# A change to a kernel

A Trainium2 kernel in raw Bass. Each change is traced through the code before it is run; then its result is given, and at the end why.

## The inputs

From the reference program:

~~~python
kernel_name = 'mk_recurrent_d1_jaxref_r8_f52d35'
~~~

The reference program's inputs, by name, type and shape:

~~~text
L0_attn_hidden_states: float32 [2, 1024, 512]
L0_attn_in_proj_w: float32 [512, 2048]
L0_attn_conv_w: float32 [1024, 4]
L0_attn_conv_b: float32 [1024]
L0_attn_x_proj_w: float32 [64, 1024]
L0_attn_dt_proj_w: float32 [1024, 32]
L0_attn_dt_bias: float32 [1024]
L0_attn_A_log: float32 [1024, 16]
L0_attn_D_param: float32 [1024]
L0_attn_out_proj_w: float32 [512, 1024]
L0_attn_dt_ln_w: float32 [32]
L0_attn_B_ln_w: float32 [16]
L0_attn_C_ln_w: float32 [16]
L0_ffn_gate_q: int32 [1376, 512]
L0_ffn_gate_scale: float32 [1376]
L0_ffn_gate_A: float32 [512, 32]
L0_ffn_gate_B: float32 [32, 1376]
L0_ffn_up_q: int32 [1376, 512]
L0_ffn_up_scale: float32 [1376]
L0_ffn_up_A: float32 [512, 32]
L0_ffn_up_B: float32 [32, 1376]
L0_ffn_down_q: int32 [512, 1376]
L0_ffn_down_scale: float32 [512]
L0_ffn_down_A: float32 [1376, 32]
L0_ffn_down_B: float32 [32, 512]
~~~

## The kernel

This version passes the check below. Parts that the changes do not touch are left out, as marked.

~~~python
from contextlib import ExitStack
import numpy as np
import concourse.bass as bass
from concourse import mybir
F32 = mybir.dt.float32
I32 = mybir.dt.int32
ALU = mybir.AluOpType
ACT = mybir.ActivationFunctionType
AX = mybir.AxisListType
P = 128
NB, L, H = 2, 1024, 512
D, NS, R, KC = 1024, 16, 32, 4
E = R + 2 * NS
I = 1376
IT = 12
IM = 116
HK, DB, TB = H // P, D // P, L // P
HALVES, DH = 2, DB // 2
CH = L // HALVES
JD = CH // P
LN_EPS, RMS_EPS = 1e-5, 1e-6
# ... lines 22 to 45 stand in the diff
        def sb(name, shape, dt=F32):
            return ctx.enter_context(nc.sbuf_tensor(name, shape, dt))
        def sem(name):
# ... lines 49 to 54 stand in the diff
        dt = sb("dt", [P, DH, L])
        dtx = sb("dtx", [P, DH, L])
        yT = sb("yT", [P, TB, DH * P])
        hb = sb("hb", [P, 2 * DH, L])
        ub = sb("ub", [P, 2, L])
        bn = sb("bn", [P, 2, L])
        hid = sb("hid", [P, IT, CH])
        w_dn = sb("w_dn", [P, IT, H])
        w_ts = sb("w_ts", [P, 2, 2 * HK * IM])
        th = sb("th", [P, 2, CH])
        ident = sb("ident", [P, P])
        cc = sb("cc", [P, DB, NCC])
# ... lines 67 to 73 left out
        tmp = hb
        wx = hb[:, DH, 0:DB * E].rearrange("p (k e) -> p k e", e=E)
        ssT = hb[0:E, DH + 1, :]
        wdt = hb[0:R, DH + 2, 0:D]
        sq = hb[:, DH + 3, 0:TB * E].rearrange("p (a e) -> p a e", e=E)
        xt = dt[:, :, :].rearrange("p i (s c) -> p (i s) c", c=H)
        gt = dtx[:, :, :].rearrange("p i (s c) -> p (i s) c", c=H)
        hid_flat = hid[:, :, :].rearrange("p a c -> p (a c)")
# ... lines 82 to 91 left out
        w_is = w_ts[:, :, 0:HK * P].rearrange("p t (k j) -> p t k j", k=HK)
        hc = cc[:, :, CW:CB + 1]
        negA = cc[:, :, AL:AL + NS]
        psA = ctx.enter_context(nc.psum_tensor("psA", [P, 2, L], F32))
        psT = ctx.enter_context(nc.psum_tensor("psT", [P, 2, 512], F32))
        psM = ctx.enter_context(nc.psum_tensor("psM", [P, 2, 512], F32))
# ... lines 98 to 108 left out
        s_wst = [sem("s_wst0"), sem("s_wst1")]
# ... lines 110 to 119 left out
        s_tfd = sem("s_Td_full")
        s_af = sem("s_A_free")
        s_mf = sem("s_M_free")
        s_w = [sem("s_w0"), sem("s_w1")]
        s_wp = sem("s_wp")
# ... lines 125 to 140 left out
        s_dtr = sem("s_dtr")
        s_abs = sem("s_abs")
        s_e = sem("s_e")
        s_e1 = sem("s_e1")
        s_ln = sem("s_ln")
        s_nd = sem("s_nd")
        s_rl = sem("s_rl")
        s_dt = sem("s_dt")
        s_dtx = sem("s_dtx")
        s_yz = sem("s_yz")
        s_B = [sem("s_B0"), sem("s_B1")]
        s_u = sem("s_u")
        s_a = sem("s_a")
        s_scan = sem("s_scan")
# ... lines 155 to 165 stand in the diff
        s_sp = sem("s_sp")
        s_o = sem("s_o")
        s_out = sem("s_out")
        CREDITS = {
            "vector": [(s_tdve, 2), (s_af, 2), (s_mf, 2), (s_deq, 2), (s_lrr, 3), (s_xc, 2), (s_scan, 2), (s_y, 1), (s_ybr, 1)],
# ... lines 171 to 177 stand in the diff
        def t_group(b, h, n, tb):
            return b * T_DVE + h * (NS * TB) + n * TB + tb
        def a_use(b, j):
            return b * A_USES + j
        def w_use(b, off):
# ... lines 183 to 198 stand in the diff
            return psM[:, 1, :] if use % 3 == 0 else psT[:, use % 3 - 1, :]
        def b_loads(b, h, pair):
            return b * (16 * HALVES * NS // 2) + (16 * (h * NS // 2 + 1)) + pair * 16
        def give_credits(engine, name):
            for s, n in CREDITS[name]:
                engine.sem_inc(s, n)
        def after_wait(engine):
            engine.sem_inc(s_past, 1)
        block = ctx.enter_context(nc.Block())
        @block.sync
        def _(sp):
# ... lines 210 to 212 left out
            def load_small():
                sp.dma_start(wx, w_x).then_inc(s_wx, 16)
                sp.dma_start(wdt, w_dt).then_inc(s_wdt, 16)
            def load_w_in(b, m):
                sp.wait_ge(s_wp, w_use(b, m) + 1)
                sp.dma_start(w_is[:, m % 2, :, :], w_in[m]).then_inc(s_w[m % 2], 16)
            def load_q(it):
# ... lines 220 to 223 left out
                else:
                    sp.dma_start(qs[0:IM, t, 0:H], dn_q[it - IT]).then_inc(s_q[t], 16)
# ... lines 226 to 229 left out
            sp.dma_start(scales[:, 0:2 * IT * IM], gu_s.to_broadcast([P, 2 * IT * IM])).then_inc(s_fc, 16)
            sp.dma_start(scales[:, 2 * IT * IM:], dn_s.to_broadcast([P, H])).then_inc(s_fc, 16)
# ... lines 232 to 239 left out
            for b in range(NB):
                for m in range(DB):
                    if m + 2 < DB:
                        load_w_in(b, m + 2)
                    if b == 0:
                        for it in range(PT * m + 2, min(PT * m + PT + 2, 2 * IT)):
                            load_q(it)
                sp.wait_ge(s_tact, t_use(b, TB + 2) + 2)
                sp.dma_start(ss_rows[b], ssT).then_inc(s_bst, 16)
                sp.wait_ge(s_bst, 16 * b + 16)
                after_wait(sp)
                for h in range(HALVES):
# ... lines 252 to 308 stand in the diff
                    load_small()
                    sp.wait_ge(s_yb, blk(b, HALVES, 0))
                    load_x(b + 1)
                    load_w_in(b + 1, 0)
                    load_w_in(b + 1, 1)
                with sp.Fori(0, TB) as tb:
                    sp.wait_ge(s_o, b * TB + tb + 1)
                    sp.dma_start(out[b, bass.ts(tb, P), :], xt[:, tb, :]).then_inc(s_out, 16)
            sp.wait_ge(s_out, NB * TB * 16 + 16)
        @block.gpsimd
        def _(pool):
# ... lines 320 to 324 left out
            def layer_norm(b):
                pool.wait_ge(s_nm, b + 1)
                after_wait(pool)
                for tb in range(TB):
                    pool.tensor_scalar(yT[:, tb, :], yT[:, tb, :], rs[:, tb:tb + 1], nm[:, tb:tb + 1],
                                       ALU.mult, ALU.add).then_inc(s_xn, 1)
            layer_norm(0)
            for b in range(NB):
                for h in range(HALVES):
                    for i in range(DH):
                        k = blk(b, h, i)
                        pool.wait_ge(s_dt, k + 1)
                        pool.tensor_tensor(dtx[:, i, :], dt[:, i, :], xc[:, h * DH + i, :],
                                           ALU.mult).then_inc(s_dtx, 1)
                        if (h == 0 and i == 0) or (h > 0 and i == DH - 1):
                            pool.wait_ge(s_tfa, t_use(b, TB))
                            if h:
                                pool.wait_ge(s_yb, blk(b, h, 0))
                            after_wait(pool)
                            pool.memset(yT[:, :, :], 0.0).then_inc(s_yz, 1)
                    pool.wait_ge(s_dtx, blk(b, h, DH))
# ... lines 346 to 365 left out
        def _(act):
            give_credits(act, "scalar")
            def layer_norm(b):
                act.wait_ge(s_mv, b * TB + TB)
                act.activation(rs[:, :], mv[:, :, 1], ACT.Sqrt, bias=LN_EPS).then_inc(s_std, 1)
                for tb in range(TB):
                    act.wait_ge(s_tfa, t_use(b, tb) + 1)
                    act.activation(xnT[:, :, tb * P:(tb + 1) * P],
                                   psT[:, tb % 2, :].rearrange("p (k t) -> p k t", k=HK),
                                   ACT.Copy).then_inc(s_tact, 1)
            act.wait_ge(s_const, 32)
            act.activation(negA, negA, ACT.Exp).then_inc(s_negA, 1)
            layer_norm(0)
            for b in range(NB):
                def start_conv(m):
                    act.wait_ge(s_wp, w_use(b, m) + 3)
                    act.wait_ge(s_xc, b * DB + m + 1)
                    act.activation(tmp[:, m % 2, :], psA[:, m % 2, :], ACT.Identity,
                                   bias=hc[:, m, KC:KC + 1], scale=hc[:, m, KC - 1:KC]).then_inc(s_acc, 1)
                act.wait_ge(s_prep, 2)
                act.wait_ge(s_y, b * DB + 1)
                start_conv(0)
                for m in range(DB):
                    if m + 1 < DB:
                        start_conv(m + 1)
                    act.wait_ge(s_af, a_use(b, m) + 3)
                    act.activation(tmp[:, 2 + m % 2, :], tmp[:, m % 2, :], ACT.Tanh).then_inc(s_thc, 1)
                    if b == 0:
                        for it in range(PT * m, min(PT * (m + 1), IT)):
                            act.wait_ge(s_lrr, 2 * it + 5)
                            act.dma_start(w_gu[it], wf[:, it % 2, :]).then_inc(s_wst[it % 2], 16)
                v = psM[:, 0, :].rearrange("p (a e) -> p a e", e=E)
                act.wait_ge(s_xp, b + 1)
                act.activation(sq, v, ACT.Square).then_inc(s_sq, 1)
                act.activation(ssm[:, :, :], v, ACT.Copy).then_inc(s_xpr, 1)
                act.wait_ge(s_ms, 2 * b + 2)
                act.activation(ms[:, :, 0:1], ms[:, :, 0:1], ACT.Sqrt, bias=RMS_EPS, scale=1.0 / R).then_inc(s_rms, 1)
                act.activation(ms[:, :, 1:3], ms[:, :, 1:3], ACT.Sqrt, bias=RMS_EPS, scale=1.0 / NS).then_inc(s_rms, 1)
# ... lines 404 to 481 stand in the diff
            def layer_norm(b, tb):
                pe.wait_ge(s_xn, b * TB + tb + 1)
                pe.wait_ge(s_tact, t_use(b, tb) + 1)
                for k in range(HK):
                    mm = pe.transpose(psT[:, tb % 2, k * P:(k + 1) * P], yT[:, tb, k * P:(k + 1) * P], ident[:, :])
                mm.then_inc(s_tfa, 1)
            def in_proj(t, dst):
                for c in range(2):
                    for k in range(HK):
                        mm = pe.matmul(psA[:, dst, c * 512:(c + 1) * 512], w_is[:, t, k, :],
                                       xnT[:, k, c * 512:(c + 1) * 512], start=(k == 0), stop=(k == HK - 1))
                return mm
            def low_rank(it):
                if it < IT:
                    for gu in range(2):
                        use = 2 * it + gu
                        pe.wait_ge(s_lrr, use + 1)
                        at = (it * 2 + gu) * IM
                        for k in range(HK):
                            mm = pe.matmul(lr_bank(use)[:, k * IM:(k + 1) * IM],
                                           at_gu[:, gu * H + k * P:gu * H + (k + 1) * P], b_gu[:, at:at + IM],
                                           start=True, stop=True)
                        mm.then_inc(s_lr, 1)
                else:
# ... lines 506 to 508 left out
                    pe.matmul(lr_bank(use)[0:IM, :], at_dn[:, at:at + IM], b_dn, start=True, stop=True).then_inc(s_lr, 1)
# ... lines 510 to 512 left out
            for b in range(NB):
                pe.wait_ge(s_tact, t_use(b, TB) + 2)
                def x_part(m):
                    pe.wait_ge(s_w[m % 2], landed(b, m))
                    pe.wait_ge(s_af, a_use(b, m) + 1)
                    in_proj(m % 2, m % 2).then_inc(s_wp, 1)
                def x_proj(k):
                    pe.wait_ge(s_xc, b * DB + k + 3)
                    for tb in range(TB):
                        mm = pe.matmul(psM[:, 0, tb * E:(tb + 1) * E], xc[:, k, tb * P:(tb + 1) * P], wx[:, k, :],
# ... lines 523 to 528 left out
                pe.wait_ge(s_mf, b * M_USES + 2)
                for m in range(DB):
                    if m + 1 < DB:
# ... lines 532 to 537 left out
                x_proj(DB - 1).then_inc(s_xp, 1)
# ... lines 539 to 541 left out
                for t in range(2):
                    pe.wait_ge(s_tact, t_use(b, TB + t) + 1)
                    after_wait(pe)
                    for a in range(TB // 2):
                        mm = pe.transpose(psT[0:E, t, a * P:(a + 1) * P], ssm[:, t * TB // 2 + a, :], ident[:, :])
                    mm.then_inc(s_tfa, 1)
                pe.wait_ge(s_tact, t_use(b, TB + 2) + 2)
                for h in range(HALVES + 1):
                    def dt_proj(i):
                        if i == 0:
                            pe.wait_ge(s_wdt, b * 48 + 16 + 32 * h)
# ... lines 553 to 578 stand in the diff
                            if h:
                                pe.wait_ge(s_ybr, blk(b, h, 0) + 1)
                        pe.wait_ge(s_tdve, t_group(b, h, n, tb) + 1)
                        for i in range(DH):
                            mm = pe.transpose(psT[:, tb % 2, i * P:(i + 1) * P],
                                              hb[:, t * DH + i, tb * P:(tb + 1) * P], ident[:, :])
                        mm.then_inc(s_tfd, 1)
                    def gate_up(n, t, q, land):
                        gu = q // 2
                        if q == 0:
                            pe.wait_ge(s_w[t], land)
                        if q % 2 == 0:
                            pe.wait_ge(s_mf, m_half(b, h, 2 * n + gu) + 1)
                        for k in range(2 * (q % 2), 2 * (q % 2) + 2):
                            at = (gu * HK + k) * IM
                            mm = pe.matmul(psM[0:IM, gu, :], w_ts[:, t, at:at + IM],
# ... lines 595 to 635 stand in the diff
                    if b + 1 < NB and tb >= TB // 2:
                        layer_norm(b + 1, 2 * tb - TB)
# ... lines 638 to 643 stand in the diff
        @block.vector
        def _(dve):
            give_credits(dve, "vector")
            def stt(out, in0, scalar, in1, op0, op1):
                return dve.scalar_tensor_tensor(out=out, in0=in0, scalar=scalar, in1=in1, op0=op0, op1=op1)
            psT_row = psT[:, :, :].rearrange("p a c -> p (a c)")
# ... lines 650 to 656 left out
            def scale_shift(b):
# ... lines 658 to 660 left out
                stt(nm[:, :], mv[:, :, 0], -1.0, rs[:, :], ALU.mult, ALU.mult).then_inc(s_nm, 1)
            def ffn_weights(it):
                t = it % 2
                dve.wait_ge(s_q[t], 16 * (it // 2) + 16)
                if it < IT:
                    dve.wait_ge(s_wst[t], 16 * (it // 2) + 16)
                    for gu in range(2):
                        sl = slice(gu * HK * IM, (gu + 1) * HK * IM)
                        at = (2 * it + gu) * IM
                        scale = scales[:, at:at + IM].rearrange("p (k i) -> p k i", k=1).to_broadcast([P, HK, IM])
# ... lines 671 to 674 left out
                    for gu in range(2):
# ... lines 676 to 678 left out
                        stt(w, lr_bank(use)[:, 0:HK * IM], LR_SCALE, w, ALU.mult, ALU.add).then_inc(s_lrr, 1)
# ... lines 680 to 696 left out
            for b in range(NB):
                def conv(m, t):
                    dve.wait_ge(s_acc, b * DB + m + 1)
                    for k in range(KC - 2, -1, -1):
                        lag = KC - 1 - k
                        if k < KC - 2:
                            dve.wait_ge(s_tap, b * (2 * DB) + 2 * m + lag - 1)
                        ins = stt(tmp[:, t, lag:L], psA[:, t, 0:L - lag], hc[:, m, k:k + 1], tmp[:, t, lag:L],
                                  ALU.mult, ALU.add)
                        ins.then_inc(s_tap if k else s_af, 1)
                def conv_silu(m, t):
                    dve.wait_ge(s_thc, b * DB + m + 1)
                    stt(xc[:, m, :], tmp[:, 2 + t, :], 1.0, tmp[:, t, :], ALU.add, ALU.mult).then_inc(s_xc, 1)
                for m in range(DB):
# ... lines 711 to 718 left out
                dve.tensor_reduce(ms[:, :, 0:1], sq[:, :, 0:R], AX.X, ALU.add).then_inc(s_ms, 1)
                dve.tensor_reduce(ms[:, :, 1:3], sq[:, :, R:E].rearrange("p a (g n) -> p a g n", g=2), AX.X,
                                  ALU.add).then_inc(s_ms, 1)
# ... lines 722 to 725 left out
                for g, (lo, hi) in enumerate([(0, R), (R, R + NS), (R + NS, E)]):
                    dve.tensor_tensor(ssm[:, :, lo:hi], ssm[:, :, lo:hi],
                                      ms[:, :, g:g + 1].to_broadcast([P, TB, hi - lo]), ALU.mult).then_inc(s_sn1, 1)
                dve.wait_ge(s_sn1, 3 * b + 3)
                dve.tensor_tensor(ssm[:, :, :], ssm[:, :, :],
                                  lnw[:, :].rearrange("p (a e) -> p a e", a=1).to_broadcast([P, TB, E]), ALU.mult
                                  ).then_inc(s_sn, 1)
                for h in range(HALVES + 1):
                    def softplus(i):
# ... lines 735 to 757 stand in the diff
                        dve.tensor_tensor_scan(hb[:, t * DH + i, :], psA[:, i % 2, :], ub[:, i % 2, :], 0.0,
                                               ALU.mult, ALU.add).then_inc(s_scan, 1)
                    def add_y(n, tb, first):
                        dve.wait_ge(s_tfd, t_group(b, h, n, tb) + 1)
                        if not first:
                            dve.wait_ge(s_tdve, t_group(b, h, n - 1, tb) + 3)
# ... lines 764 to 817 stand in the diff
                    stt(gt[:, tb, :], psM[:, tb % 2, :], 0.5, gt[:, tb, :], ALU.mult, ALU.mult).then_inc(s_mf, 1)
                    if b + 1 < NB and tb == 0:
                        statistics(b + 1)
                    if b + 1 < NB and tb == 1:
                        scale_shift(b + 1)
def kernel(**inputs):
# ... lines 824 to 827 left out
    def pad(a, axis):
        width = [(0, 0)] * a.ndim
        width[axis] = (0, IT * IM - I)
        return np.pad(a, width)
    def per_channel(a):
        return a.reshape(DB, P, -1).transpose(1, 0, 2)
    def ffn_in(q):
        return pad(q, 0).reshape(IT, IM, HK, P).transpose(0, 3, 2, 1)
    A, F = "L0_attn_", "L0_ffn_"
    gu = ("gate", "up")
    data = {
        "x": arr(A + "hidden_states"),
        "w_in": arr(A + "in_proj_w").reshape(HK, P, 2 * DB, P).transpose(2, 1, 0, 3),
# ... lines 841 to 856 left out
    args = [nc.dram_tensor(n, a.shape, mybir.dt.from_np(a.dtype), kind="ExternalInput").ap() for n, a in data.items()]
    args.append(nc.dram_tensor("out_dram", (NB, L, H), F32, kind="ExternalOutput").ap())
# ... lines 859 to 861 left out
~~~

## The check

Each version is built for the chip and then run in the instruction-level simulator with its race detector on. The run must end, and the outputs must be finite and agree with the reference within bounds. A version can fail by a data race, a semaphore race, a deadlock, NaN or inf, wrong values, a read of memory that it has not written, or a refusal by the build. The simulator fills memory that was never written with NaN and refuses most reads of bytes that still belong to an earlier tile.

## Change 1, to the kernel above

~~~diff
--- before.py
+++ after.py
@@ -22,24 +22,34 @@
 Q_ZERO, Q_STEP, LR_SCALE = 7.5, 0.005, 0.02
 CW, CB, DTB, DP, AL = 0, KC, KC + 1, KC + 2, KC + 3
 NCC = AL + NS
-FILL = 4
-MIX = [("z", 0), ("z", 1), ("g", 0), ("z", 2), ("g", 1), ("z", 3), ("g", 2), ("g", 3)]
-W_USES = 2 * DB + HALVES * IT
-FILL_AT = [[[], [0], [1], [2]], [[], [0], [1], [2]]]
-def w_z(h, i):
-    return DB + IT + MIX.index(("z", i)) if h == 0 else W_USES - DH + i
-def w_g(h, n):
-    if h == 0:
-        return DB + n
-    return DB + IT + (MIX.index(("g", n)) if n < FILL else DH + n)
+W_HALF = IT + DH
+W_USES = DB + HALVES * W_HALF
+FILL = 2
+LATE = IT - FILL
+STEPS = [("z", i, s) for i in range(DH) for s in range(2 * HK)] + [("d", j, s) for j in range(CH // P)
+                                                                  for s in range(IT)]
+QUARTERS = 4 * (NS - LATE)
+def steps_of(p):
+    return STEPS[len(STEPS) * p // QUARTERS:len(STEPS) * (p + 1) // QUARTERS]
+def ends(p):
+    done = []
+    for kind, i, s in steps_of(p):
+        if kind == "z" and s % HK == HK - 1:
+            done.append(("z", i, s // HK))
+        if kind == "d" and s == IT - 1:
+            done.append(("d", i, 0))
+    return done
+SP_LATE = ([("B", LATE), ("Z", 0), ("B", LATE + 1), ("Z", 1), ("B", LATE + 2), ("z", 0, 0), ("Z", 2), ("z", 0, 1),
+            ("B", LATE + 3), ("z", 1, 0), ("Z", 3), ("z", 1, 1), ("z", 2, 0), ("B", LATE + 4), ("z", 2, 1),
+            ("z", 3, 0), ("B", LATE + 5), ("z", 3, 1), ("d", 0, 0), ("d", 1, 0), ("back",), ("d", 2, 0), ("d", 3, 0)])
 T_ACT = TB + 2
 T_DVE = HALVES * NS * TB
 LR_USES = 3 * IT
 PT = 3
-A_USES = 2 * DB
-M_HALF = 2 * IT + JD
+A_USES = DB
+M_HALF = 2 * IT + 2 * DH + JD
+TH_HALF = DH + JD // 2
 M_USES = HALVES * M_HALF + TB
-DOWN = IT - FILL
 def build(nc, x, w_in, chan, w_x, w_dt, ln_w, w_out, gu_q, gu_s, gu_at, gu_b, dn_q, dn_s, dn_at, dn_b, out):
     ctx = ExitStack()
     with ctx:
@@ -49,6 +59,7 @@
             return ctx.enter_context(nc.semaphore(name))
         w_gu = nc.dram_tensor("w_gu_scratch", [IT, P, 2 * HK * IM], F32).ap()
         ss_rows = nc.dram_tensor("ss_rows_scratch", [NB, E, L], F32).ap()
+        z_rows = nc.dram_tensor("z_scratch", [NB, DB, P, L], F32).ap()
         g_rows = nc.dram_tensor("g_scratch", [NB, L, H], F32).ap()
         xnT = sb("xnT", [P, HK, L])
         xc = sb("xc", [P, DB, L])
@@ -155,11 +166,11 @@
         s_fg = sem("s_fg")
         s_fd = sem("s_fd")
         s_th = sem("s_th")
-        s_gst = [sem("s_gst0"), sem("s_gst1")]
+        s_ths = [sem("s_ths0"), sem("s_ths1")]
         s_yb = sem("s_yb")
         s_ybr = sem("s_ybr")
         s_zv = sem("s_zv")
-        s_thz = sem("s_thz")
+        s_zl = sem("s_zl")
         s_y = sem("s_y")
         s_wo = sem("s_wo")
         s_xg = sem("s_xg")
@@ -171,7 +182,7 @@
             "scalar": [(s_tact, 2), (s_wst[0], 16), (s_wst[1], 16)],
             "tensor": [(s_wp, 2)],
             "gpsimd": [(s_u, 8)],
-            "sync": [(s_gst[0], 16), (s_gst[1], 16), (s_out, 16)],
+            "sync": [(s_ths[0], 16), (s_ths[1], 16), (s_out, 16)],
         }
         def t_use(b, j):
             return b * T_ACT + j
@@ -183,16 +194,22 @@
             return b * W_USES + off
         def landed(b, off):
             return b * (8 * W_USES) + 16 * (off // 2 + 1)
+        def w_half(h, n):
+            return DB + h * W_HALF + n
         def m_half(b, h, j):
             return b * M_USES + h * M_HALF + j
         def unit(b, h, n, i):
             return b * (HALVES * NS * DH) + h * NS * DH + n * DH + i
-        def ffn(b, h, n):
-            return b * (HALVES * IT) + h * IT + n
+        def fg_use(b, h, n):
+            return b * (HALVES * W_HALF) + h * W_HALF + n
+        def m_late(b, h, kind, i, c):
+            return m_half(b, h, 2 * IT + (2 * i + c if kind == "z" else 2 * DH + i))
+        def th_done(b, h, kind, i, c):
+            return (b * HALVES + h) * (IT + 2 * DH + JD) + IT + (2 * i + c if kind == "z" else 2 * DH + i) + 1
+        def th_stored(b, h, n):
+            return 16 * ((b * HALVES + h) * TH_HALF + n + 2)
         def soft_tmp(i):
-            return (2, 3) if i % 2 == 0 else (DH, DH + 3)
-        def dt_buf(h, i):
-            return i % 2 if h == 0 else 0
+            return (hb[:, DH, :], hb[:, DH + 3, :]) if i % 2 == 0 else (ub[:, 0, :], ub[:, 1, :])
         def blk(b, h, i):
             return b * DB + h * DH + i
         def lr_bank(use):
@@ -252,57 +269,55 @@
                     def load_b(n, t):
                         sp.wait_ge(s_u, unit(b, h, n, 0) + 4)
                         sp.dma_start(bn[:, t, :], ss_rows[b, bass.ds(n + R, 1), :].to_broadcast([P, L])).then_inc(s_B[t], 16)
-                    def load_g(n, off):
+                    def load_g(n, off, t):
                         sp.wait_ge(s_wp, w_use(b, off) + 1)
                         sp.dma_start(w_ts[:, t, :], w_gu[n]).then_inc(s_w[t], 16)
-                    def load_z(hz, i):
-                        off = w_z(hz, i)
+                    def load_z(i):
+                        off = w_half(h, IT + i)
                         sp.wait_ge(s_wp, w_use(b, off) + 1)
-                        sp.dma_start(w_is[:, off % 2, :, :], w_in[DB + hz * DH + i]).then_inc(s_w[off % 2], 16)
-                    def store_gate(j):
-                        sp.wait_ge(s_mf, m_half(b, h, 2 * IT + j) + 3)
-                        sp.dma_start(g_rows[b, (h * JD + j) * P:(h * JD + j + 1) * P, :], th[:, j % 2, :]
-                                     ).then_inc(s_gst[j % 2], 16)
-                    if h == 0:
-                        if b == 0:
-                            for t in range(2):
-                                sp.wait_ge(s_wst[t], 16 + 16 * IT // 2)
-                            after_wait(sp)
-                        for n in range(FILL):
-                            t = w_g(h, n) % 2
-                            load_g(n, w_g(h, n))
-                    with sp.Fori(0, DOWN // 2) as g:
+                        sp.dma_start(w_is[:, off % 2, :, :], w_in[DB + h * DH + i]).then_inc(s_w[off % 2], 16)
+                    def store(kind, i, c):
+                        t = c if kind == "z" else i % 2
+                        sp.wait_ge(s_mf, m_late(b, h, kind, i, c) + 3)
+                        if kind == "z":
+                            place = z_rows[b, h * DH + i, :, c * CH:(c + 1) * CH]
+                        else:
+                            place = g_rows[b, (h * JD + i) * P:(h * JD + i + 1) * P, :]
+                        sp.dma_start(place, th[:, t, :]).then_inc(s_ths[t], 16)
+                    if b == 0 and h == 0:
+                        for t in range(2):
+                            sp.wait_ge(s_wst[t], 16 + 16 * IT // 2)
+                        after_wait(sp)
+                    for n in range(FILL):
+                        load_g(n, w_half(h, n), n % 2)
+                    with sp.Fori(0, LATE // 2) as g:
                         for t in range(2):
                             load_b(2 * g + t, t)
-                            load_g(2 * g + (FILL + t), 2 * g + (w_g(h, FILL) + t))
-                    for n in range(DOWN, NS):
-                        load_b(n, n % 2)
-                        if n < DOWN + 2:
-                            load_z(h, n - DOWN)
-                        if n >= DOWN + 4 and n % 2 == 0:
-                            store_gate((n - DOWN) // 2 - 2)
-                    store_gate(JD - 2)
-                    store_gate(JD - 1)
+                            load_g(2 * g + (FILL + t), 2 * g + (w_half(h, FILL) + t), t)
+                    for what in SP_LATE:
+                        if what[0] == "B":
+                            load_b(what[1], what[1] % 2)
+                        elif what[0] == "Z":
+                            load_z(what[1])
+                        elif what[0] == "back":
+                            sp.wait_ge(s_tfd, t_group(b, h, NS - 1, 0))
+                            for t in range(2):
+                                sp.wait_ge(s_ths[t], th_stored(b, h, DH - 1))
+                            for i in range(DH):
+                                sp.dma_start(hb[:, i, :], z_rows[b, h * DH + i]).then_inc(s_zl, 16)
+                        else:
+                            store(*what)
                     if h == 0:
                         sp.wait_ge(s_tfd, t_group(b, h, NS, 0))
                         sp.dma_start(wdt, w_dt).then_inc(s_wdt, 16)
                         sp.dma_start(ssT[0:R, :], ss_rows[b, 0:R, :]).then_inc(s_wdt, 16)
-                        for kind, i in MIX[2:]:
-                            if kind == "z":
-                                load_z(h, i)
-                            else:
-                                t = w_g(1, i) % 2
-                                load_g(i, w_g(1, i))
-                    else:
-                        load_z(h, 2)
-                        load_z(h, 3)
                 sp.wait_ge(s_fd, b * TB + TB)
                 sp.dma_start(hid[:, 0:DB, :], w_out).then_inc(s_wo, 16)
                 sp.wait_ge(s_a, unit(b, HALVES, 0, 0))
                 sp.dma_start(xt, x[b].rearrange("(a p) h -> p a h", p=P)).then_inc(s_xg, 16)
                 sp.wait_ge(s_u, unit(b, HALVES, 0, 0) + 8)
                 for t in range(2):
-                    sp.wait_ge(s_gst[t], b * (16 * TB // 2) + (16 * TB // 2 + 16))
+                    sp.wait_ge(s_ths[t], th_stored(b, HALVES - 1, TH_HALF - 1))
                 sp.dma_start(gt, g_rows[b].rearrange("(a p) h -> p a h", p=P)).then_inc(s_xg, 16)
                 if b + 1 < NB:
                     sp.wait_ge(s_tfd, t_group(b, HALVES, 0, 0))
@@ -404,78 +419,73 @@
                 for t in range(2):
                     act.wait_ge(s_tfa, t_use(b, TB + t) + 1)
                     act.activation(ssT[:, t * 512:(t + 1) * 512], psT[0:E, t, :], ACT.Copy).then_inc(s_tact, 1)
-                for h in range(HALVES + 1):
+                for h in range(HALVES):
                     def softplus(i):
                         k = blk(b, h, i)
                         e, w = soft_tmp(i)
+                        v = psA[:, i % 2, :]
                         bias = cc[:, h * DH + i, DTB:DTB + 1]
                         act.wait_ge(s_dtp, k + 1)
                         if i >= 2:
                             act.wait_ge(s_dt, k - 1)
-                        act.activation(tmp[:, e, :], psA[:, dt_buf(h, i), :], ACT.Abs, bias=bias).then_inc(s_abs, 1)
-                        act.activation(dt[:, i, :], psA[:, dt_buf(h, i), :], ACT.Relu, bias=bias).then_inc(s_dtr, 1)
+                        act.activation(e, v, ACT.Abs, bias=bias).then_inc(s_abs, 1)
+                        act.activation(dt[:, i, :], v, ACT.Relu, bias=bias).then_inc(s_dtr, 1)
                         act.wait_ge(s_abs, k + 1)
-                        act.activation(tmp[:, e, :], tmp[:, e, :], ACT.Exp, scale=-1.0).then_inc(s_e, 1)
+                        act.activation(e, e, ACT.Exp, scale=-1.0).then_inc(s_e, 1)
                         act.wait_ge(s_e, k + 1)
-                        act.activation(tmp[:, w, :], tmp[:, e, :], ACT.Identity, bias=1.0).then_inc(s_e1, 1)
+                        act.activation(w, e, ACT.Identity, bias=1.0).then_inc(s_e1, 1)
                         act.wait_ge(s_e1, k + 1)
                         act.wait_ge(s_nd, k + 1)
-                        act.activation(tmp[:, w, :], tmp[:, w, :], ACT.Ln).then_inc(s_ln, 1)
-                    def tanh_z(i):
-                        act.wait_ge(s_wp, w_use(b, w_z(h - 1, i)) + 3)
-                        if i >= 2:
-                            act.wait_ge(s_y, blk(b, h - 1, i))
-                        act.activation(tmp[:, i % 2, :], psA[:, 1, :], ACT.Tanh, scale=0.5).then_inc(s_thz, 1)
+                        act.activation(w, w, ACT.Ln).then_inc(s_ln, 1)
                     def decay(n, i):
                         act.wait_ge(s_scan, unit(b, h, n, i) + 1)
                         act.activation(psA[:, i % 2, :], dt[:, i, :], ACT.Exp,
                                        scale=negA[:, h * DH + i, bass.ds(n, 1)]).then_inc(s_a, 1)
                     def tanh_gate(n, t):
-                        act.wait_ge(s_fg, ffn(b, h, n) + 1)
+                        act.wait_ge(s_fg, fg_use(b, h, n) + 1)
                         act.activation(th[0:IM, t, :], psM[0:IM, 0, :], ACT.Tanh, scale=0.5).then_inc(s_th, 1)
-                    def tanh_down(j):
-                        act.wait_ge(s_fd, b * TB + h * JD + j + 1)
-                        if j < 2:
-                            act.wait_ge(s_mf, m_half(b, h, 2 * (IT - 2 + j) + 1) + 3)
+                    def tanh_late(kind, i, c):
+                        t = c if kind == "z" else i % 2
+                        if kind == "d":
+                            act.wait_ge(s_fd, b * TB + h * JD + i + 1)
+                        elif c == 0:
+                            act.wait_ge(s_fg, fg_use(b, h, IT + i) + 1)
                         else:
-                            act.wait_ge(s_gst[j % 2], b * (16 * TB // 2) + 16 * (h * JD // 2 + j // 2 + 1))
-                        act.activation(th[:, j % 2, :], psM[:, j % 2, :], ACT.Tanh, scale=0.5).then_inc(s_th, 1)
-                    if h == HALVES:
-                        for i in range(DH):
-                            tanh_z(i)
-                        if b + 1 < NB:
-                            layer_norm(b + 1)
-                        break
+                            act.wait_ge(s_wp, w_use(b, w_half(h, IT + i)) + 3)
+                        if kind == "z" and i == 0:
+                            act.wait_ge(s_mf, m_half(b, h, 2 * (IT - 2 + c) + 1) + 3)
+                        else:
+                            act.wait_ge(s_ths[t], th_stored(b, h, (i if kind == "z" else DH + i // 2) - 1))
+                        act.activation(th[:, t, :], psM[:, t, :], ACT.Tanh, scale=0.5).then_inc(s_th, 1)
                     for t in range(2):
-                        act.wait_ge(s_gst[t], b * (16 * TB // 2) + 16 * (h * JD // 2 + 1))
+                        act.wait_ge(s_ths[t], th_stored(b, h, -1))
                     if h == 0:
                         act.wait_ge(s_out, b * (TB * 16) + 16)
                     for i in range(DH):
                         softplus(i)
-                        if h:
-                            tanh_z(i)
-                        for n in FILL_AT[h][i]:
-                            tanh_gate(n, n % 2)
+                        if i == 1:
+                            tanh_gate(0, 0)
                     act.wait_ge(s_dt, blk(b, h, DH))
-                    if h:
-                        act.wait_ge(s_af, a_use(b, DB + h * DH) + 2)
                     for i in range(DH):
                         decay(0, i)
-                    tanh_gate(FILL - 1, (FILL - 1) % 2)
-                    with act.Fori(0, DOWN // 2) as g:
+                    tanh_gate(FILL - 1, FILL - 1)
+                    with act.Fori(0, LATE // 2) as g:
                         for t in range(2):
                             n = 2 * g + t
                             for i in range(DH):
                                 decay(n + 1, i)
                                 if i == 2:
                                     tanh_gate(n + FILL, t)
-                    for n in range(DOWN, NS):
-                        for i in range(DH):
-                            if n + 1 < NS:
-                                decay(n + 1, i)
-                            if i == 1 and n % 2 == 0 and n > DOWN:
-                                tanh_down((n - DOWN) // 2 - 1)
-                    tanh_down(JD - 1)
+                    for p in range(QUARTERS):
+                        if p + 4 < QUARTERS:
+                            decay(LATE + 1 + p // 4, p % 4)
+                        if p:
+                            for what in ends(p - 1):
+                                tanh_late(*what)
+                    for what in ends(QUARTERS - 1):
+                        tanh_late(*what)
+                if b + 1 < NB:
+                    layer_norm(b + 1)
         @block.tensor
         def _(pe):
             give_credits(pe, "tensor")
@@ -553,26 +563,20 @@
                             pe.wait_ge(s_af, a_use(b, DB) + 2)
                             if h:
                                 pe.wait_ge(s_scan, unit(b, h, 0, 0) + 2)
-                        elif h or i > 1:
-                            pe.wait_ge(s_dtr, blk(b, h, i) if h else blk(b, h, i - 1))
+                        if i > 1:
+                            pe.wait_ge(s_dtr, blk(b, h, i - 1))
                         m = (h * DH + i) * P
                         for c in range(2):
-                            mm = pe.matmul(psA[:, dt_buf(h, i), c * 512:(c + 1) * 512], wdt[:, m:m + P],
+                            mm = pe.matmul(psA[:, i % 2, c * 512:(c + 1) * 512], wdt[:, m:m + P],
                                            ssT[0:R, c * 512:(c + 1) * 512], start=True, stop=True)
                         mm.then_inc(s_dtp, 1)
-                    def back_and_z(i):
-                        off = w_z(h - 1, i)
+                    def turn_back(i):
                         pe.wait_ge(s_tdve, t_group(b, h, 0, 0) + 2)
                         pe.wait_ge(s_ybr, blk(b, h - 1, i) + 1)
                         for tb in range(TB):
                             mm = pe.transpose(psT[:, tb // 4, tb % 4 * P:(tb % 4 + 1) * P],
                                               yT[:, tb, i * P:(i + 1) * P], ident[:, :])
                         mm.then_inc(s_yb, 1)
-                        pe.wait_ge(s_w[off % 2], landed(b, off))
-                        pe.wait_ge(s_af, a_use(b, DB + (h - 1) * DH + i) + 2)
-                        if i == 0:
-                            pe.wait_ge(s_scan, unit(b, h, 0, 0) + 2)
-                        in_proj(off % 2, 1).then_inc(s_wp, 1)
                     def turn(n, t, tb):
                         if tb == 0:
                             pe.wait_ge(s_scan, unit(b, h, n, DH) + 2)
@@ -595,41 +599,53 @@
                                            xnT[:, k, h * CH:(h + 1) * CH], start=(k == 0), stop=(k == HK - 1))
                         if q % 2 == 1:
                             mm.then_inc(s_fg if gu == 0 else s_wp, 1)
-                    def down(j, q):
-                        if q == 0:
-                            pe.wait_ge(s_mf, m_half(b, h, 2 * IT + j) + 1)
-                        if q == 7 and j == 0:
+                    def z_part(i, step):
+                        off = w_half(h, IT + i)
+                        c, k = divmod(step, HK)
+                        if step == 0:
+                            pe.wait_ge(s_w[off % 2], landed(b, off))
+                        if k == 0:
+                            pe.wait_ge(s_mf, m_late(b, h, "z", i, c) + 1)
+                        mm = pe.matmul(psM[:, c, :], w_is[:, off % 2, k, :], xnT[:, k, c * 512:(c + 1) * 512],
+                                       start=(k == 0), stop=(k == HK - 1))
+                        if k == HK - 1:
+                            mm.then_inc(s_fg if c == 0 else s_wp, 1)
+                    def down(j, k):
+                        if k == 0:
+                            pe.wait_ge(s_mf, m_late(b, h, "d", j, 0) + 1)
+                        if k == IT - 1 and j == 0:
                             pe.wait_ge(s_mf, m_half(b, h, 2 * IT - 1) + 3)
-                        for k in range(IT * q // 8, IT * (q + 1) // 8):
-                            mm = pe.matmul(psM[:, j % 2, :], hid[0:IM, k, j * P:(j + 1) * P], w_dn[0:IM, k, :],
-                                           start=(k == 0), stop=(k == IT - 1))
-                        if q == 7:
+                        mm = pe.matmul(psM[:, j % 2, :], hid[0:IM, k, j * P:(j + 1) * P], w_dn[0:IM, k, :],
+                                       start=(k == 0), stop=(k == IT - 1))
+                        if k == IT - 1:
                             mm.then_inc(s_fd, 1)
                     if h == HALVES:
                         for i in range(DH):
-                            back_and_z(i)
+                            turn_back(i)
                         break
                     for i in range(DH):
                         dt_proj(i)
                         if h:
-                            back_and_z(i)
-                        for n in FILL_AT[h][i] + [FILL - 1] * (i == DH - 1):
-                            off = w_g(h, n)
+                            turn_back(i)
+                        if i % 2 == 1:
                             for q in range(4):
-                                gate_up(n, off % 2, q, landed(b, off))
-                    with pe.Fori(0, DOWN // 2) as g:
+                                gate_up(i // 2, i // 2, q, landed(b, w_half(h, i // 2)))
+                    with pe.Fori(0, LATE // 2) as g:
                         for t in range(2):
                             for q in range(4):
                                 turn(2 * g + t, t, 2 * q)
                                 turn(2 * g + t, t, 2 * q + 1)
-                                gate_up(2 * g + (FILL + t), t, q, landed(b, w_g(h, FILL)) + 16 * g)
-                    for n in range(DOWN, NS):
-                        for q in range(4):
-                            turn(n, n % 2, 2 * q)
-                            turn(n, n % 2, 2 * q + 1)
-                            down((n - DOWN) // 2, 4 * (n % 2) + q)
+                                gate_up(2 * g + (FILL + t), t, q, landed(b, w_half(h, FILL)) + 16 * g)
+                    for p in range(QUARTERS):
+                        n, q = LATE + p // 4, p % 4
+                        turn(n, n % 2, 2 * q)
+                        turn(n, n % 2, 2 * q + 1)
+                        for kind, i, step in steps_of(p):
+                            if kind == "z":
+                                z_part(i, step)
+                            else:
+                                down(i, step)
                 pe.wait_ge(s_wo, 16 * b + 16)
-                pe.wait_ge(s_y, DB * b + DB + 1)
                 if b + 1 < NB:
                     pe.wait_ge(s_ybr, blk(b, HALVES, 0) + 1)
                 for tb in range(TB):
@@ -638,6 +654,8 @@
                         layer_norm(b + 1, 2 * tb - TB + 1)
                     pe.wait_ge(s_mf, m_half(b, HALVES, 0) + tb + 1)
                     for k in range(DB):
+                        if tb == 0:
+                            pe.wait_ge(s_y, b * DB + k + 2)
                         mm = pe.matmul(psM[:, tb % 2, :], xc[:, k, tb * P:(tb + 1) * P], hid[:, k, :],
                                        start=(k == 0), stop=(k == DB - 1))
                     mm.then_inc(s_sp, 1)
@@ -735,23 +753,19 @@
                         k = blk(b, h, i)
                         e, w = soft_tmp(i)
                         dve.wait_ge(s_e1, k + 1)
-                        stt(tmp[:, e, :], tmp[:, w, :], -1.0, tmp[:, e, :], ALU.add, ALU.subtract).then_inc(s_nd, 1)
+                        stt(e, w, -1.0, e, ALU.add, ALU.subtract).then_inc(s_nd, 1)
                         dve.wait_ge(s_nd, k + 1)
                         dve.wait_ge(s_ln, k + 1)
-                        dve.tensor_tensor(tmp[:, e, :], tmp[:, w, :], tmp[:, e, :], ALU.subtract).then_inc(s_rl, 1)
+                        dve.tensor_tensor(e, w, e, ALU.subtract).then_inc(s_rl, 1)
                         dve.wait_ge(s_rl, k + 1)
-                        dve.tensor_tensor(dt[:, i, :], dt[:, i, :], tmp[:, e, :], ALU.add).then_inc(s_dt, 1)
-                    def add_dx(i):
+                        dve.tensor_tensor(dt[:, i, :], dt[:, i, :], e, ALU.add).then_inc(s_dt, 1)
+                    def finish_y(i):
                         k, m = blk(b, h - 1, i), (h - 1) * DH + i
                         dve.wait_ge(s_yb, k + 1)
                         stt(xc[:, m, :], xc[:, m, :], cc[:, m, DP:DP + 1], psT_row, ALU.mult, ALU.add).then_inc(s_ybr, 1)
-                    def gate_z(i):
-                        k, m, v = blk(b, h - 1, i), (h - 1) * DH + i, tmp[:, i % 2, :]
-                        dve.wait_ge(s_thz, k + 1)
-                        stt(v, v, 1.0, psA[:, 1, :], ALU.add, ALU.mult).then_inc(s_af, 1)
+                        dve.wait_ge(s_zl, 16 * k + 16)
                         dve.wait_ge(s_ybr, k + 2)
-                        dve.wait_ge(s_af, a_use(b, DB + (h - 1) * DH + i) + 3)
-                        stt(xc[:, m, :], xc[:, m, :], 0.5, v, ALU.mult, ALU.mult).then_inc(s_y, 1)
+                        stt(xc[:, m, :], xc[:, m, :], 0.5, tmp[:, i, :], ALU.mult, ALU.mult).then_inc(s_y, 1)
                     def scan(n, t, i):
                         dve.wait_ge(s_a, unit(b, h, n, i) + 1)
                         dve.wait_ge(s_u, unit(b, h, n, i) + 9)
@@ -764,54 +778,58 @@
                         stt(yT[:, tb, :], psT[:, tb % 2, :], ssm[:, tb, bass.ds(n + (R + NS), 1)], yT[:, tb, :],
                             ALU.mult, ALU.add).then_inc(s_tdve, 1)
                     def silu_gate(n, t):
-                        dve.wait_ge(s_th, b * (HALVES * NS) + h * NS + n + 1)
+                        dve.wait_ge(s_th, (b * HALVES + h) * (IT + 2 * DH + JD) + n + 1)
                         stt(th[0:IM, t, :], th[0:IM, t, :], 1.0, psM[0:IM, 0, :], ALU.add, ALU.mult).then_inc(s_mf, 1)
                     def hidden(n, t):
-                        dve.wait_ge(s_wp, w_use(b, w_g(h, n) if isinstance(n, int) else n + (w_g(h, FILL) - FILL)) + 3)
+                        dve.wait_ge(s_wp, w_use(b, n + w_half(h, 0)) + 3)
                         dve.wait_ge(s_mf, m_half(b, h, 2 * n) + 3)
                         stt(hid[0:IM, n, :], th[0:IM, t, :], 0.5, psM[0:IM, 1, :], ALU.mult, ALU.mult).then_inc(s_mf, 1)
-                    def silu_down(j):
-                        dve.wait_ge(s_th, b * (HALVES * NS) + (h * NS + IT + j + 1))
-                        stt(th[:, j % 2, :], th[:, j % 2, :], 1.0, psM[:, j % 2, :], ALU.add, ALU.mult).then_inc(s_mf, 1)
-                    def slot(n, t, first=False, last=False, gate=None, up=None, dn=None):
+                    def silu_late(kind, i, c):
+                        t = c if kind == "z" else i % 2
+                        dve.wait_ge(s_th, th_done(b, h, kind, i, c))
+                        stt(th[:, t, :], th[:, t, :], 1.0, psM[:, t, :], ALU.add, ALU.mult).then_inc(s_mf, 1)
+                    def slot(n, t, first=False, gate=None, up=None):
                         for i in range(DH):
-                            if not last:
-                                scan(n + 1, 1 - t, i)
+                            scan(n + 1, 1 - t, i)
                             add_y(n, 2 * i, first)
-                            if i == DH - 1 and gate is not None:
+                            if i == DH - 1:
                                 silu_gate(gate, t)
                             add_y(n, 2 * i + 1, first)
-                            if i == 0 and up is not None:
+                            if i == 0:
                                 hidden(up, 1 - t)
-                            if i == 1 and dn is not None:
-                                silu_down(dn)
                     if h == HALVES:
                         for i in range(DH):
-                            add_dx(i)
-                            gate_z(i)
+                            finish_y(i)
                         break
                     for i in range(DH):
-                        if h:
-                            add_dx(i)
                         softplus(i)
                         if h:
-                            gate_z(i)
-                        for n in FILL_AT[h][i]:
-                            silu_gate(n, n % 2)
-                            hidden(n, n % 2)
+                            finish_y(i)
+                        if i == 1:
+                            silu_gate(0, 0)
+                            hidden(0, 0)
                     dve.wait_ge(s_yz, b * HALVES + h + 1)
                     for i in range(DH):
                         scan(0, 0, i)
-                    silu_gate(FILL - 1, (FILL - 1) % 2)
+                    silu_gate(FILL - 1, FILL - 1)
                     slot(0, 0, first=True, gate=FILL, up=FILL - 1)
-                    with dve.Fori(0, DOWN // 2 - 1) as g:
+                    with dve.Fori(0, LATE // 2 - 1) as g:
                         slot(2 * g + 1, 1, gate=2 * g + (FILL + 1), up=2 * g + FILL)
                         slot(2 * g + 2, 0, gate=2 * g + (FILL + 2), up=2 * g + (FILL + 1))
-                    slot(DOWN - 1, 1, gate=IT - 1, up=IT - 2)
-                    slot(DOWN, 0, up=IT - 1)
-                    for n in range(DOWN + 1, NS):
-                        slot(n, n % 2, last=(n == NS - 1), dn=None if n % 2 else (n - DOWN) // 2 - 1)
-                    silu_down(JD - 1)
+                    slot(LATE - 1, 1, gate=IT - 1, up=IT - 2)
+                    for p in range(QUARTERS):
+                        n, q = LATE + p // 4, p % 4
+                        if n + 1 < NS:
+                            scan(n + 1, 1 - n % 2, q)
+                        add_y(n, 2 * q, False)
+                        if p:
+                            for what in ends(p - 1):
+                                silu_late(*what)
+                        add_y(n, 2 * q + 1, False)
+                        if p == 0:
+                            hidden(IT - 1, 1)
+                    for what in ends(QUARTERS - 1):
+                        silu_late(*what)
                 dve.wait_ge(s_xg, 32 * b + 32)
                 for tb in range(TB):
                     dve.wait_ge(s_sp, b * TB + tb + 1)
~~~

### Trace

1. Hunks, in order.
- Constants: `W_HALF`=16, `W_USES`=40, `FILL`=2, `LATE`=10, `STEPS` of 32 z plus 48 d = 80, `QUARTERS`=24, `A_USES`=8, `M_HALF`=36, `TH_HALF`=6, `M_USES`=80.
- DRAM: new `z_rows`.
- Semaphores: `s_gst` becomes `s_ths`; `s_thz` goes; `s_zl` comes, as a single semaphore.
- Index helpers; `soft_tmp` now names `hb[DH]`, `hb[DH+3]` and `ub`.
- Sync: loads, stores of `th`, and a "back" of four DMAs into `hb[:, 0..3, :]`.
- Act: softplus operands, `tanh_late` from psM.
- Tensor: z projection goes to psM in steps; `turn_back`; `s_y` wait per k.
- Vector: `finish_y`, `silu_late`, loop over `QUARTERS`.

2. Weight slots. `s_wp` has credit 2 and rises once per x_part, gate_up (gu=1) and z (c=1): 8+2*(12+4)=40 per b, equal to `W_USES`. `w_half(h,n)`=8+16h+n keeps the parity of n, so a rolled load with `t` is in slot n%2. Each slot takes 20 loads per b, or 320 = 8*40, which matches `landed`. A load waits for `off+1`, i.e. use off-2 done. One DMA per `s_w[t]` is in flight at a time. Closed.

3. psM. Uses per half: 12 gates, 12 ups, 8 z, 4 d = 36. Gate/up use 2n+gu is in bank gu, z use 24+2i+c in bank c, d use 32+i in bank i%2. Each is a parity match. The wait `m+1` with credit 2 means uses through m-2 are done. DVE order: gate 0, up 0, gate 1, then slot 0 gives up 1, gate 2; the middle slot 5 gives up 6, gate 7; slot 9 gives up 10, gate 11; p=0 gives up 11; then z and d in order. The count and order agree. `down` at j=0, k=11 waits for use 23, which is `hid` row 11. Closed.

4. th. `s_th` rises 12+8+4=24 per half, as in `silu_gate` and `th_done`. Slot stores: 4 z and 2 d = 6. `th_stored(b,h,n)`=16*(6H+n+2) with credit 16 means store n has landed. Can two stores share `s_ths[t]` in flight? Store i needs its silu, which needs `tanh_late`, which waits for store i-1 in that slot. No. For z i=0, th is freed by `hidden(10+c)`: use 21 or 23, `+3`. Closed.

5. Deadlock in the late part? Steps per p are 80p//24. z(0,0) ends at index 3 in p=1, z(0,1) at 7 in p=2, z(1,0) at 11 in p=3, z(1,1) at 15 in p=4, z(3,1) at 31 in p=9; the d ends are in p=13, 16, 20, 23. Act and DVE serve `ends(p-1)` at p. The tensor engine at p=2 issues both turns before it waits for silu of z(0,0), so DVE gets its `add_y(4)` input. At p=0, `B`12 needs the products of n=10, whose buffers slot 9 has consumed. `Z`2 follows z(0,0), silu at p=2, and is needed at index 16, p=5. `Z`3 follows z(1,0), silu at p=4, needed at index 24, p=7. `B`14 follows z(2,0), silu at p=6, needed for scan 14 at p=12. `B`15 follows z(3,0), silu at p=9, needed at p=16. "back" waits for turn 14, complete at p=19; store d(2) then follows silu at p=21. No cycle shows.

6. Do softplus temporaries in `ub` collide? Act writes `ub` in softplus(1), after `s_dtp`, and `dt_proj(0)` waited for all scans of the previous half. The pool products start after `s_dtx` for all four i, each of which waited for `s_dt` through i=3; the last reader of `ub[0]`, `ub[1]` signals or precedes that. `hb[DH]` and `hb[DH+3]` follow turn 15 through `wdt`'s load behind `s_tfd`. `ssT` and `wdt` are at DH+1 and DH+2, not touched. Closed. All new ScalarE and VectorE operands are fp32 in SBUF or PSUM, with at most one PSUM input.

7. psA without z: conv increments `s_af` 8 per b, equal to `A_USES`. `dt_proj(0)` waits for 8b+10, and for h=1 also all scans; i>1 waits for relu of i-2, behind abs on ScalarE, which the Trainium skill calls strict FIFO. Closed.

8. z_rows contents and hb[0..3]. Before "back", `s_ths[t] >= th_stored(b,h,3)` covers all four z stores of each slot, and by step 4 d increments cannot fill in. `s_tfd >= t_group(b,h,15,0)` means turn 14 has read hb[0..3]; scan 15 writes hb[4..7]. Those bytes are then untouched until `finish_y`. For b=1, `start_conv` waits for `s_y >= 8b+1`, all finished. Closed.

9. Does `finish_y` know that its row has landed? The writer is
`for i in range(DH): sp.dma_start(hb[:, i, :], z_rows[b, h * DH + i]).then_inc(s_zl, 16)`
with nothing between the four DMAs. The waiter is `dve.wait_ge(s_zl, 16 * k + 16)`, k=blk(b,h-1,i). For b=0, first half: k=0..3, waits at 16, 32, 48, 64, while up to 64 counts are in flight together. Each DMA over 128 partitions posts 16 separate +1s from 16 engines. The value 16 can be, for instance, 12 from row 0 and 4 from row 1, with row 0 incomplete. The Trainium skill, on DMA semaphores ("Why a DMA increments its semaphore by 16 and not by 1"), describes just this: two in-flight DMAs on one semaphore let the wait for k pass early, and stale partitions were observed. It also says that two DMAs through one engine are not ordered, so issue from one queue does not help.

10. Does something else order it? Between "back" and the first `finish_y`, SP waits for `s_mf` on d2 and d3, for `s_tfd`, then issues `wdt` and `ssT`. None of those waits is on `s_zl`. DVE reaches `finish_y(0)` through `s_e1`, `s_ln` and `s_yb`, which come from `s_wdt` and the transposes; `s_wdt` reaching its value says nothing of the `s_zl` DMAs. The next wait, 32, has the same trouble with rows 2 and 3; only 64 is exact. In h=2 of each b the same shape returns with k=4..7.

11. Contrast with the other shared DMA semaphores whose waits are printed. `s_wdt` takes two DMAs but its wait, b*48+16+32h, is for the total; `s_xg` waits for 32b+32, a total; `s_out` waits for totals; `s_B`, `s_w` and `s_ths` are per slot. Only `s_zl` is waited on at partial sums of concurrent DMAs.

12. Final projection: `s_y >= b*DB+k+2` with credit 1 means `finish_y(k)` is done; it is needed only at tb=0 since later tb follow. `hid[:, 0:DB]` is loaded after `s_fd` totals 8 per b. Closed.

13. Weighing: counts, banks and progress hold. The one fault is `s_zl`: waits at 16, 32 and 48 can be met by different DMAs' increments. In most schedules the rows would have landed long before, so values and NaN are less likely; a detector that judges orderings would report the wait itself, ahead of the read of `tmp[:, i, :]`. The forecast is a semaphore race. The remaining doubt is whether the detector treats DMAs of one queue as ordered.

Verdict before the run: it fails with a semaphore race (chance of passing: 21 in 100).

### Result

The version failed with a semaphore race.

~~~text
SemaphoreRace: DVE (I-6933) waits for semaphore $169 s_zl >= 80, which can be met by SP (I-352) (incremented it to 80) and also by SP (I-355) (incremented it to 128): on hardware the wait may pass after either.
~~~

## Trying a fix

Step 9 of the trace found it: DVE's wait `s_zl >= 80` is row k=4, and SP's I-352 (80) and I-355 (128) belong to one batch in flight. The wait has to be exact; step 11 gives the model, a wait for the total. All rows share this line, so one edit covers them.

~~~diff
--- before.py
+++ after.py
@@ -764,5 +764,5 @@
                         dve.wait_ge(s_yb, k + 1)
                         stt(xc[:, m, :], xc[:, m, :], cc[:, m, DP:DP + 1], psT_row, ALU.mult, ALU.add).then_inc(s_ybr, 1)
-                        dve.wait_ge(s_zl, 16 * k + 16)
+                        dve.wait_ge(s_zl, 16 * blk(b, h, 0))
                         dve.wait_ge(s_ybr, k + 2)
                         stt(xc[:, m, :], xc[:, m, :], 0.5, tmp[:, i, :], ALU.mult, ALU.mult).then_inc(s_y, 1)
~~~

The waits become 64, 128, 192 and 256, each the whole count issued so far, so no DMA of a batch can stand in for another. The next batch follows `s_tfd`, hence scans that VectorE runs after these waits. The loads in "back" depend on no `finish_y` of their own batch, so no cycle arises. No semaphore or space is added. What remains is a second fault that this report hid; the printed counts show none. Chance of passing: 87 in 100.

The patched version passed the check.

The run confirms that waiting for the batch total ends the report, and shows no second fault; the patched version was not run on a chip. The patch cures the fault. It gives up the row-by-row start: `finish_y(0)` now waits for all four rows. One semaphore per row, at the declaration of `s_zl`, would have kept that overlap; no run tried it. The totals 64, 128, 192 and 256 recount correctly.

## Why change 1 failed

Of the counts on a semaphore that several DMAs in flight share, only the full one proves that they have landed; the rule is the Trainium skill's, on why a DMA increments its semaphore by 16. Before the change no such wait existed: the z projection stayed in psA and passed by `s_wp` and `s_thz`, with no DMA between.

The batch read at h=1 has the same shape but was not the one reported. Likely the checker counts the later `s_wdt` loads as proof; no run tested it. On a chip the old wait could pass with `tmp[:, i, :]` partly stale, so harm is possible.

The trace in hindsight. The forecast was right. Step 9 decided it, and the last sentence of step 10 names the batch in the message. One detail there is off: k is 4..7 at h=2 for b=0 only; for b=1 it is 12..15. Step 10 also goes too far in saying that `s_wdt` "says nothing of the `s_zl` DMAs". By the Trainium skill's page on DMA, a semaphore increment lands only after every earlier write from its engine, so a later load that uses the same engines, waited for in full, does speak for the earlier batch. That covers at most the batch read at h=1; after the one read at h=2 no such load is waited for. Steps 9 and 13 go too far in the same way where they apply the fault to the waits at 16, 32 and 48, which are all at h=1: VectorE reaches them behind the full `s_wdt` count. Steps 4 and 5 recount correctly: 6 stores per slot and half, and the z and d ends from 80*p//24. The result settles the doubt of step 13 for the batch at h=2: being on one queue did not make the early wait exact. The wait for 16, which VectorE reaches before the wait for 80, passed in this run without a report. Steps 6 and 8 lean partly on pool lines left out.

To carry over. When a change issues several DMAs back to back on one semaphore, check each wait that asks for the running share of one of them. It is safe only if the increments that it does not count are ordered after the wait or after those that it counts, or if something else waited for proves that the increments that it counts have landed. Otherwise wait for the total of all DMAs then in flight, or give each DMA its own semaphore. Being issued from the same queue does not make the share exact.
